# A change to a kernel

A Trainium2 kernel in raw Bass. Each change is traced through the code before it is run; then its result is given, and at the end why.

## The inputs

From the reference program:

~~~python
kernel_name = 'mk_macaron_d1_jaxref_r8_5e2197'
~~~

The reference program's inputs, by name, type and shape:

~~~text
L0_attn_x: float32 [2, 512, 256]
L0_attn_wq: float32 [2048, 256]
L0_attn_wk: float32 [512, 256]
L0_attn_wv: float32 [512, 256]
L0_attn_wo: float32 [256, 2048]
L0_ffn_gate_w: float32 [32, 256]
L0_ffn_Wg: float32 [32, 256, 96]
L0_ffn_Wu: float32 [32, 256, 96]
L0_ffn_Wd: float32 [32, 96, 256]
L0_ffn_cWg: float32 [16, 256, 128]
L0_ffn_cWu: float32 [16, 256, 128]
L0_ffn_cWd: float32 [16, 128, 256]
~~~

## The kernel

This version passes the check below. Parts that the changes do not touch are left out, as marked.

~~~python
import numpy as np
import concourse.bass as bass
from concourse import mybir
from contextlib import ExitStack
P = 128
B, S, D = 2, 512, 256
T = B * S
TT = T // P
SB = S // P
KD = D // P
H, HKV, DH = 16, 4, 128
GROUPS = H // HKV
# ... lines 13 to 28 left out
QUAD_AT = [SEQ.index(E + q) for q in range(SLOT_TILES - E)]
XG, YB, ZB = 4, 4, 6
LAG = 8
HALF = S // 2
# ... lines 33 to 35 left out
def macaron_kernel(nc, x_in, gate, w_exp, w_ch, w_down, w_up_piece, w_down_piece, wq, wk, wv, wo, decay, key_decay, cos, sin, ident, tri, iotas, iota16, out):
# ... lines 37 to 42 left out
    with ctx:
        def sb(name, shape, dt=f32):
            return ctx.enter_context(nc.sbuf_tensor(name, shape, dt))
        def sem(name):
            return ctx.enter_context(nc.semaphore(name))
# ... lines 48 to 55 left out
        xn_sb = sb("xn_sb", [P, TT, D])
        shared = sb("shared", [P, 8 * S + KD * T])
        xnT = shared[:, 8 * S:].rearrange("p (k t) -> p k t", k=KD)
        ident_sb = sb("ident_sb", [P, P])
# ... lines 60 to 98 left out
        slot_r = sb("slot_r", [P, TOP_K, TT], f16)
        grains_up = sb("grains_up", [1, 1], i32)
        n_quads = sb("n_quads", [1, 1], i32)
        grain_ge = sb("grain_ge", [GRAINS, E])
        grain_e = sb("grain_e", [GRAINS, 1])
        grain_e_sb = sb("grain_e_sb", [1, GRAINS], i32)
        ids = sb("ids", [P, QW], i32)
        ids_sum = sb("ids_sum", [P, QW])
        dest_k = sb("dest_k", [P, QW])
        dest_empty = sb("dest_empty", [P, QW])
        dest = sb("dest", [P, QW], i32)
        rot = sb("rot", [P, 2, S])
        cos_sb, sin_sb = rot[:, 0, :], rot[:, 1, :]
        wkv_sb = sb("wkv_sb", [P, 2, KD, DH])
        wk_sb, wv_sb = wkv_sb[:, 0, :, :], wkv_sb[:, 1, :, :]
        wq_all = sb("wq_all", [P, 2, KD, DH])
        wq_sb = [wq_all[:, u, :, :] for u in range(2)]
        wo_all = sb("wo_all", [P, 2, D])
        wo_sb = [wo_all[:, u, :] for u in range(2)]
        decay_all = sb("decay_all", [P, 2, S])
        decay_sb = [decay_all[:, u, :] for u in range(2)]
        rope = shared[:, 4 * S:8 * S].rearrange("p (a s) -> p a s", s=S)
# ... lines 121 to 131 stand in the diff
        key_decay_sb = sb("key_decay_sb", [P, 2 * H])
        oT_all = sb("oT_all", [P, 2 * S])
        oT = [oT_all[:, u * S:(u + 1) * S] for u in range(2)]
        with nc.sbuf_tensor("w_exp_sb", [P, E * EXP_COLS], f32) as w_exp_sb:
# ... lines 136 to 145 stand in the diff
        room = room[:, 2 * KD * T:]
        oT_hi, oT_lo = [[room[:, (2 * a + u) * S:(2 * a + u + 1) * S] for u in range(2)] for a in range(2)]
        room = room[:, 4 * S:]
        w_whole = {("q", u): wq_all[:, u, :, :].rearrange("p k n -> p (k n)") for u in range(2)}
        w_whole |= {("o", u): wo_sb[u] for u in range(2)}
        w_whole |= {("k", 0): wkv_sb[:, 0, :, :].rearrange("p k n -> p (k n)")}
        w_hi, w_lo = [{key: room[:, (a + 5 * b) * D:(a + 5 * b + 1) * D] for a, key in enumerate(w_whole)} for b in range(2)]
        chosen = probs_all[:, 0:TT * TOP_K * E].rearrange("p (t k e) -> p t k e", t=TT, k=TOP_K)
        xg = [decay_all[:, u // 2, (u % 2) * D:(u % 2 + 1) * D] for u in range(XG)]
        xgT = [oT_all[:, u * D:(u + 1) * D].rearrange("p (k t) -> p k t", k=KD) for u in range(2)]
        silu_g = [rot[:, 0, u * WI:(u + 1) * WI] for u in range(2)]
        act = [rot[:, 1, u * WI:(u + 1) * WI] for u in range(2)]
        actT = [wkv_sb[:, u, :, :] for u in range(2)]
        y_sb = [probs_all[:, u * D:(u + 1) * D] for u in range(YB)]
        z_rooms = [kqT[:, 0:2, :].rearrange("p a s -> p (a s)"), kqT[:, 2:4, :].rearrange("p a s -> p (a s)"),
                   rope[:, 0:2, :].rearrange("p a s -> p (a s)"), rope[:, 2:4, :].rearrange("p a s -> p (a s)"),
                   oT_all[:, :], probs_all[:, 0:TOP_K * D]]
        z_sb = [room.rearrange("p (k d) -> p k d", d=D) for room in z_rooms]
        up_piece = [shared[:, j * UP_COLS:(j + 1) * UP_COLS] for j in range(4)]
        down_piece = [shared[:, 4 * UP_COLS + j * DOWN_COLS:4 * UP_COLS + (j + 1) * DOWN_COLS] for j in range(4)]
        hot_r = rope[:, :, :].rearrange("p a s -> p (a s)").bitcast(f16).rearrange("p (k r t) -> p k r t", r=P, t=TT)
        hot_q = v_all[:, :].bitcast(f16).rearrange("p (k q t) -> p k q t", q=QW, t=TT)
        slot_pick = oT_all[:, :].rearrange("p (t k e) -> p t k e", t=TT, k=TOP_K)
        dest_hot = kqT[:, 0, 0:TOP_K * QW].rearrange("p (k q) -> p k q", q=QW)
        bank = [ctx.enter_context(nc.psum_tensor(f"bank{i}", [P, 512], f32)) for i in range(8)]
        xT_ps = [bank[0], bank[1]]
        logit_ps = [bank[2 + i % 6] for i in range(TT)]
        rank_ps, ids_ps, grain_ps = bank[3], bank[5], bank[6]
        h_ps, aT_ps, y_ps = [bank[2], bank[3]], [bank[4], bank[5]], [bank[6], bank[7]]
        o_ps, sc_ps = bank[1], [bank[2], bank[3]]
        res_ps = [bank[4 + i // 2][:, (i % 2) * D:(i % 2 + 1) * D] for i in range(TT)]
# ... lines 177 to 181 left out
        xn_ready, xnT_mm, xnT_copied = sem("xn_ready"), sem("xnT_mm"), sem("xnT_copied")
# ... lines 183 to 190 left out
        w_split_hi, w_split, xnT_split, o_split = sem("w_split_hi"), sem("w_split"), sem("xnT_split"), sem("o_split")
# ... lines 192 to 205 left out
        kv_in, wq_in, wo_in, decay_in = sem("kv_in"), sems("wq_in", 2), sems("wo_in", 2), sems("decay_in", 2)
        kv_copied = sem("kv_copied")
        idle_ready = sem("idle_ready")
        proj_mm, rope_read, roped = sem("proj_mm"), sem("rope_read"), sem("roped")
        scores_mm, masked = sem("scores_mm"), sems("masked", 2)
        v_scaled, q_scaled = sem("v_scaled"), sem("q_scaled")
        pv_mm, o_copied, wo_mm = sem("pv_mm"), sem("o_copied"), sem("wo_mm")
# ... lines 213 to 216 left out
            return n % buffers, n // buffers
        def uses(l, t, s, buffers):
            return (l * SLOT_TILES + t - s + buffers - 1) // buffers
        def skip(eng, l, t, rings):
            for ring in rings:
                for s, signal in enumerate(ring):
                    eng.wait_ge(signal, uses(l, t, s, len(ring)))
                    left = uses(l + 1, 0, s, len(ring)) - uses(l, t, s, len(ring))
                    if left:
                        eng.sem_inc(signal, left)
        def quads_used(eng, l):
            eng.wait_ge(used_ready, l + 1)
            return eng.value_load(n_quads[0:1, 0:1], min_val=0, max_val=SLOT_TILES - E)
        def further_quads(eng, quads, alone, done, t=MIN_TILES):
            if t >= SLOT_TILES:
                done(SLOT_TILES)
                return
            end = min(t + GROUP, SLOT_TILES)
            with eng.If(quads <= t - E):
                done(t)
            with eng.Else():
# ... lines 238 to 261 stand in the diff
            return (kind, 0 if kind == "k" else n % 2)
        split_order = [key for n in range(-1, UNITS) for key in splits(n)]
        order = projections(-1, None)
        for n in range(UNITS):
# ... lines 266 to 272 stand in the diff
            for i in range(TT):
                n = l * TT + i
                if between and i == ZB:
                    between()
                if n >= ZB:
                    sp.wait_ge(x_done, n - ZB + 1)
                sp.dma_start(z_sb[n % ZB], z_dram[l][i * P * TOP_K:(i + 1) * P * TOP_K, :]
                             .rearrange("(p k) d -> p k d", k=TOP_K)).then_inc(z_in[n % ZB], 16)
        def piece_experts(engine, q):
            _, es = nc.values_load_multi_w_load_instructions(
                grain_e_sb[0:1, 4 * q:4 * q + 4], engines=(engine,), min_val=0, max_val=E - 1,
                skip_runtime_bounds_check_because="clamped to E - 1")
            return es
        def stage_up(eng, l, q, es, signal):
            if q >= 1:
                s, n = slot_of(l, QUAD_AT[q - 1])
                eng.wait_ge(h_mm[s], n + 1)
            for j in range(4):
                eng.dma_start(up_piece[j], w_up_piece[bass.ds(es[j], 1), :, :].rearrange("e p n -> p (e n)")).then_inc(signal, 16)
        def stage_down(eng, l, q, es, signal):
            if q >= 1:
# ... lines 294 to 301 left out
                es = piece_experts(mybir.EngineType.SP, q)
                stage_up(sp, l, q, es, up_staged[l])
                stage_down(sp, l, q, es, down_staged[l])
        @block.sync
        def _(sp):
            for i in range(TT):
                sp.dma_start(x_sb[:, i, :], x_in[i * P:(i + 1) * P, :]).then_inc(x_loaded[i], 16)
                if i == 1:
                    sp.dma_start(ident_sb[:], ident[:, :]).then_inc(gate_in, 16)
                    sp.dma_start(gate_sb[:], gate[:, :, :]).then_inc(gate_in, 16)
            sp.dma_start(tri_sb[:], tri[:, :, :]).then_inc(const_in, 16)
            sp.dma_start(iota16_sb[:], iota16[:, :, :]).then_inc(const_in, 16)
            sp.dma_start(iotas_sb[:], iotas[:, :]).then_inc(const_in, 16)
            sp.dma_start(key_decay_sb[:], key_decay[:, :]).then_inc(const_in, 16)
            def load_chunk(c):
                sp.dma_start(w_exp_sb[:, 2 * c * EXP_COLS:2 * (c + 1) * EXP_COLS].rearrange("p (e n) -> p e n", e=2), w_exp[2 * c:2 * c + 2, :, :].rearrange("e p n -> p e n")).then_inc(w_in[c], 16)
                sp.dma_start(w_ch_sb[:, c * CH_COLS:(c + 1) * CH_COLS], w_ch[c, :, :]).then_inc(w_in[c], 16)
                sp.dma_start(w_down_sb[:, c * 2 * D:(c + 1) * 2 * D].rearrange("p (e n) -> p e n", e=2), w_down[2 * c:2 * c + 2, :, :].rearrange("e p n -> p e n")).then_inc(w_in[c], 16)
            for c in range(NCH):
                if c >= NCH - BEHIND:
                    sp.wait_ge(xg_ready[0][max(0, c - (NCH - XG))], 16)
# ... lines 323 to 354 stand in the diff
                             w_exp[2 * c:2 * c + 2, :, :].rearrange("e p n -> p e n")).then_inc(w_reloaded, 16)
            stage_quads(sp, 1)
            load_results(sp, 1)
            for i in range(TT):
                sp.wait_ge(x_done, TT + i + 1)
                sp.dma_start(out[i * P:(i + 1) * P, :], x_sb[:, i, :]).then_inc(out_stored, 16)
            sp.wait_ge(out_stored, 16 * TT)
        def split_lo(pool, key):
            buffer = split_buffer(key)
            pool.wait_ge(w_split_hi, split_order.index(key) + 1)
            nc.gpsimd.tensor_tensor(w_lo[buffer], w_whole[buffer], w_hi[buffer].bitcast(f32),
                                    ALU.subtract).then_inc(w_split, 1)
        def moe_pool(pool, l):
            pool.wait_ge(xn_stored[l], 16 * TT)
            pool.wait_ge(ids_ready, l + 1)
            def gather(t):
                s, n = slot_of(l, t, XG)
                pool.wait_ge(xg_used[s], n)
                pool.indirect_dma_start(out=xg[s], out_offset=None, in_=xn_dram[l][:, :],
                                        in_offset=bass.IndirectOffsetOnAxis(ap=ids[:, SEQ[t]:SEQ[t] + 1], axis=0)
                                        ).then_inc(xg_ready[l][t % XG], 16)
# ... lines 376 to 398 left out
            tiles(0, MIN_TILES)
            quads = quads_used(pool, l)
            for t in range(MIN_TILES - LAG, MIN_TILES):
                scatter(t)
            further_quads(pool, quads, alone, done)
            lag = 0 if l else 5
            for i in range(TT + lag):
                n = l * TT + i
                if i < TT:
                    pool.wait_ge(z_scaled, n + 1)
                    nc.gpsimd.tensor_tensor(x_sb[:, i, :], x_sb[:, i, :], z_sb[n % ZB][:, TOP_K - 1, :], ALU.add).then_inc(x_part, 1)
                if l == 0 and i == TT - 1:
                    for key in splits(-1):
                        split_lo(pool, key)
                if l == 0 and i >= lag:
                    pool.wait_ge(xnT_copied, TT + i - lag + 1)
                    cols = slice((i - lag) * P, (i - lag + 1) * P)
                    nc.gpsimd.tensor_tensor(xnT_lo[:, :, cols], xnT[:, :, cols], xnT_hi[:, :, cols].bitcast(f32),
                                            ALU.subtract).then_inc(xnT_split, 1)
        @block.gpsimd
        def _(pool):
# ... lines 420 to 443 stand in the diff
                        add_rotated(p)
                if n >= 0:
                    for key in splits(n):
                        split_lo(pool, key)
                    for p in projections(n, "behind"):
                        if p in rotated:
                            add_rotated(p)
            moe_pool(pool, 1)
        def split_hi(act_e, key):
            kind, n = key
            if kind == "k":
                act_e.wait_ge(kv_in, (n + 1) * 32)
            else:
                act_e.wait_ge({"q": wq_in, "o": wo_in}[kind][n % 2], (n // 2 + 1) * 16)
# ... lines 458 to 482 stand in the diff
            n = l * TT + i
            act_e.wait_ge(z_in[n % ZB], 16 * (n // ZB + 1))
            z = z_sb[n % ZB][:, TOP_K - 1, :]
            nc.scalar.activation(z, z, ACT.Copy, scale=wgt[:, i, TOP_K - 1:TOP_K]).then_inc(z_scaled, 1)
        def norm_act(act_e, s, beside=None):
            def transposed(i):
                n = s * TT + i
                if s != 1:
                    act_e.wait_ge(xn_ready, n + 1)
                    act_e.dma_start(xn_dram[s // 2][i * P:(i + 1) * P, :], xn_sb[:, i, :]).then_inc(xn_stored[s // 2], 16)
                act_e.wait_ge(xnT_mm, n + 1)
                rows = xT_ps[n % 2][:, 0:D].rearrange("p (k t) -> p k t", k=KD)
                ins = nc.scalar.activation(xnT[:, :, i * P:(i + 1) * P], rows, ACT.Copy)
                if s == 1:
                    ins = nc.scalar.activation(xnT_hi[:, :, i * P:(i + 1) * P], rows, ACT.Copy)
                ins.then_inc(xnT_copied, 1)
            if s >= 1:
                nc.scalar.activation(table_warm[:, s:s + 1], ones_e[:, s:s + 1], ACT.Sqrt)
            if s == 1:
                for i in range(3):
                    scale_results(act_e, 0, i)
            for i in range(TT):
# ... lines 505 to 514 left out
                if s == 1 and i == TT - 3:
                    for key in splits(-1):
                        split_hi(act_e, key)
            for i in range(TT - lag, TT):
                transposed(i)
        def moe_act(act_e, l, beside=None):
# ... lines 521 to 528 left out
            def results_out(t):
                s, n = slot_of(l, t)
                act_e.wait_ge(y_mm[s], n + 1)
                y, _ = slot_of(l, t, YB)
                if t >= YB:
                    act_e.wait_ge(y_scattered[l][t % YB], t // YB * 16)
                nc.scalar.activation(y_sb[y], y_ps[s][:, 0:D], ACT.Copy).then_inc(y_copied, 1)
            def tiles(a, b):
                for t in range(a, b):
                    silu(t)
                    if t >= 2:
                        results_out(t - 2)
            def alone(t):
                silu(t)
                results_out(t)
            def done(t):
                skip(act_e, l, t, [silu_ready, [y_copied]])
            tiles(0, MIN_TILES)
            quads = quads_used(act_e, l)
            results_out(MIN_TILES - 2)
            results_out(MIN_TILES - 1)
            further_quads(act_e, quads, alone, done)
        @block.scalar
# ... lines 552 to 563 stand in the diff
                    scale_values(act_e, n + 1)
                for key in splits(n):
                    split_hi(act_e, key)
                for p in projections(n, "behind"):
                    if p in copied:
                        copy_projected(act_e, p)
                if n == UNITS - 1:
                    for i in range(SB):
                        residual_out(i)
                act_e.wait_ge(pv_mm, n + 1)
                if n >= 2:
                    act_e.wait_ge(wo_mm, n - 1)
                nc.scalar.activation(oT_hi[n % 2], o_ps[:, :], ACT.Copy).then_inc(o_copied, 1)
            def last_residuals():
                for i in range(SB, TT):
                    residual_out(i)
            moe_act(act_e, 1, last_residuals)
            for i in range(TT):
                scale_results(act_e, 1, i)
        def norm_dve(dve, tick, s, beside=None):
            done = {}
            def after(key):
                if key in done:
                    dve.wait_ge(dve_step, done[key])
# ... lines 588 to 628 left out
        def normalise(dve, s, i):
# ... lines 630 to 635 left out
            nc.vector.tensor_scalar(xn_sb[:, i, :], x_sb[:, i, :], mv[:, i, 0:1], rstd[:, i:i + 1],
                                    ALU.subtract, ALU.mult).then_inc(xn_ready, 1)
        def route_dve(dve, tick, link, l):
# ... lines 639 to 667 left out
            link(nc.vector.tensor_tensor_scan(grains_incl[:], ones_e[:], grains[:], 0.0, ALU.mult, ALU.add))
# ... lines 669 to 671 left out
            link(nc.vector.tensor_scalar(moved[:], grains_excl[:], float(GRAIN), float((E - 1) * P), ALU.mult, ALU.add))
            link(nc.vector.scalar_tensor_tensor(slot_moved[:], rank, float(P), moved[:].unsqueeze(1).broadcast_to([P, TT, E]),
                                                ALU.is_ge, ALU.mult))
            link(nc.vector.tensor_tensor(slot_te[:], rank, slot_moved[:], ALU.add))
            link(nc.vector.tensor_tensor(slot_pick, chosen, slot_te[:].unsqueeze(2).broadcast_to([P, TT, TOP_K, E]),
                                         ALU.mult))
# ... lines 678 to 684 left out
            for k in range(TOP_K):
# ... lines 686 to 690 left out
                nc.vector.tensor_tensor(hot_q[:, k, :, :], hot_q[:, k, :, :], tok16[:].unsqueeze(1).broadcast_to([P, QW, TT]),
                                        ALU.mult).then_inc(hot_q_ready, 1)
# ... lines 693 to 700 left out
            link(nc.vector.scalar_tensor_tensor(dest_hot, ids4, 0.0, iota_k.unsqueeze(2).broadcast_to([P, TOP_K, QW]),
                                                ALU.is_gt, ALU.mult))
            nc.vector.scalar_tensor_tensor(dest_empty[:], ids_sum[:], 0.0, dump, ALU.is_equal, ALU.mult)
            link(nc.vector.tensor_reduce(dest_k[:], dest_hot.rearrange("p k q -> p q k"), AX.X, ALU.add))
            link(nc.vector.scalar_tensor_tensor(dest_k[:], ids_sum[:], float(TOP_K), dest_k[:], ALU.mult, ALU.add))
# ... lines 706 to 709 left out
            link(nc.vector.scalar_tensor_tensor(wgt[:], top_exp[:], 0.5, top_sum[:].unsqueeze(2).broadcast_to([P, TT, TOP_K]),
                                                ALU.mult, ALU.mult))
# ... lines 712 to 716 left out
        def experts_dve(dve, l):
# ... lines 718 to 729 left out
            def product(t):
# ... lines 731 to 733 left out
                nc.vector.tensor_tensor(act[s][:, 0:MI], silu_g[s][:, 0:MI], h_ps[s][:, WI:WI + MI], ALU.mult)
                nc.vector.scalar_tensor_tensor(act[s][:, MI:WI], silu_g[s][:, MI:WI], SMALL_SCALE,
                                               h_ps[s][:, WI + MI:2 * WI], ALU.mult, ALU.mult).then_inc(act_ready[s], 1)
# ... lines 737 to 752 left out
            product(MIN_TILES - 1)
            hidden_in(MIN_TILES - 1)
            further_quads(dve, quads, alone, done)
        def combine(dve, l, i, k):
            n = l * TT + i
            if k == 0:
                dve.wait_ge(x_part, n + 1)
            return nc.vector.scalar_tensor_tensor(x_sb[:, i, :], z_sb[n % ZB][:, k, :], wgt[:, i, k:k + 1], x_sb[:, i, :],
                                                  ALU.mult, ALU.add)
        def attention_dve(dve):
            dve.wait_ge(const_in, 16 * (N_CONST + 2))
            def rotate(p):
                if p not in rotated:
                    return
                r = rotated.index(p)
                dve.wait_ge(proj_mm, order.index(p) + 1)
                if r >= 2:
                    dve.wait_ge(roped, r - 1)
                h = DH // 2
                ps = proj_bank[order.index(p)]
                nc.vector.tensor_tensor(rope_a[r % 2], ps[:, :], cos_sb, ALU.mult)
# ... lines 774 to 786 stand in the diff
            def split_output(n):
                dve.wait_ge(o_copied, n + 1)
# ... lines 789 to 797 stand in the diff
                mask(n, 0)
                for p in projections(n, "scores"):
                    rotate(p)
                mask(n, 1)
                for p in projections(n, "behind"):
                    rotate(p)
            return lambda: split_output(UNITS - 1)
        @block.vector
        def _(dve):
            chain = [0]
            def tick(ins):
                chain[0] += 1
                ins.then_inc(dve_step, 1)
                return chain[0]
            def link(ins):
                dve.wait_ge(dve_step, tick(ins))
            nc.vector.memset(idle_ones[:], 1.0).then_inc(idle_ready, 1)
            link(nc.vector.memset(ones_e[:], 1.0))
            norm_dve(dve, tick, 0)
            route_dve(dve, tick, link, 0)
            experts_dve(dve, 0)
# ... lines 819 to 834 left out
        def keep_busy(count):
            for _ in range(count):
                nc.tensor.matmul(bank[7][:, 0:P], idle_ones[:], idle_ones[:], start=True, stop=True)
        def transpose_rows(pe, s, after=None):
            for i in range(TT):
                n = s * TT + i
                pe.wait_ge(xn_ready, n + 1)
                if n >= 2:
                    pe.wait_ge(xnT_copied, n - 1)
                for k in range(KD):
                    ins = nc.tensor.transpose(xT_ps[n % 2][:, k * P:(k + 1) * P], xn_sb[:, i, k * P:(k + 1) * P], ident_sb[:])
# ... lines 846 to 850 left out
        def moe_pe(pe, l):
            def logits(i):
                pe.wait_ge(xnT_copied, 2 * l * TT + i + 1)
# ... lines 854 to 878 left out
            nc.tensor.transpose(grain_ps[0:1, 0:GRAINS], grain_e[:, 0:1], ident_sb[0:GRAINS, 0:GRAINS]).then_inc(grain_e_mm, 1)
# ... lines 880 to 882 left out
            def rows_T(t):
# ... lines 884 to 887 left out
                for k in range(KD):
                    ins = nc.tensor.transpose(xT_ps[s][:, k * P:(k + 1) * P], xg[g][:, k * P:(k + 1) * P], ident_sb[:])
# ... lines 890 to 898 left out
            def staged(t, early, late):
                if SEQ[t] >= MIN_TILES:
                    pe.wait_ge(late[l], 64 * (SEQ[t] - MIN_TILES + 1))
                elif SEQ[t] >= E:
# ... lines 903 to 920 left out
            def act_T(t):
# ... lines 922 to 924 left out
                nc.tensor.transpose(aT_ps[s][0:MI, 0:P], act[s][:, 0:MI], ident_sb[:])
                nc.tensor.transpose(aT_ps[s][:, P:2 * P], act[s][:, MI:WI], ident_sb[:]).then_inc(actT_mm[s], 1)
# ... lines 927 to 942 left out
                    if t >= 3:
                        down(t - 3)
                    if l == 0 and SEQ[t] < E and SEQ[t] % 2 == 0:
                        pe.wait_ge(w_in[SEQ[t] // 2], 48)
                    if l == 1 and t == 0:
                        pe.wait_ge(w_reloaded, 16 * NCH)
                    up(t)
            def alone(t):
                rows_T(t)
                up(t)
                act_T(t)
                down(t)
            def done(t):
                skip(pe, l, t, [xg_used, h_mm, actT_mm, y_mm])
            tiles(0, MIN_TILES)
            quads = quads_used(pe, l)
            act_T(MIN_TILES - 2)
            down(MIN_TILES - 3)
            act_T(MIN_TILES - 1)
            down(MIN_TILES - 2)
            down(MIN_TILES - 1)
# ... lines 964 to 988 stand in the diff
                        for k in range(KD):
                            i = b * SB + t
# ... lines 991 to 1028 stand in the diff
                        pe.wait_ge(q_scaled, n + 1)
# ... lines 1030 to 1049 stand in the diff
                i = 2 * pair
                pe.wait_ge(x_done, i + 2)
                nc.tensor.matmul(bank[4 + pair][:, :], ident_sb[:], x_sb[:, i:i + 2, :], start=True, stop=False, skip_group_check=True)
            def beside(i):
                if i == 2:
                    residual(0)
                if i == 4:
                    residual(1)
                if i == 7:
                    for p in projections(-1, None):
                        project(p)
            transpose_rows(pe, 1, beside)
            for n in range(UNITS):
                scores(n, 0)
                for p in projections(n, "scores"):
                    project(p)
                scores(n, 1)
                if n == 0:
                    residual(3)
                    pe.wait_ge(kv_copied, 1)
                    residual(2)
                if n >= 1:
                    output(n - 1)
                for p in projections(n, "behind"):
                    project(p)
                products(n)
            output(UNITS - 1)
        @block.tensor
        def _(pe):
            pe.wait_ge(idle_ready, 1)
            keep_busy(16)
            pe.wait_ge(gate_in, 32)
            moe_pe(pe, 0)
            attention_pe(pe)
            moe_pe(pe, 1)
def _constants():
    f = np.float32
    half = np.arange(0, DH, 2, dtype=f) / f(DH)
    inv_freq = (f(1.0) / np.power(f(10000.0), half)).astype(f)
    ang = np.arange(S, dtype=f)[:, None] * inv_freq[None, :]
    c, s = np.cos(ang).astype(f).T, np.sin(ang).astype(f).T
    cos = np.concatenate([c, c], 0)
    sin = np.concatenate([s, -s], 0)
    lam = np.exp2(-8.0 * np.arange(1, H + 1, dtype=f) / f(H)).astype(f)
    diff = np.arange(HALF, dtype=f)[None, :] - np.arange(P, dtype=f)[:, None]
    within = np.where(diff[None] >= 0, np.exp(-lam[:, None, None] * np.maximum(diff, 0)[None]), 0.0)
    to_query = np.exp(-lam[:, None, None] * np.arange(1, HALF + 1, dtype=f)[None, None, :]) * np.ones((H, P, 1))
    decay = np.concatenate([within, to_query], 2).astype(f)
    key = (np.arange(P)[:, None, None] + P * np.arange(2)[None, None, :]).astype(f)
    key_decay = np.exp(-lam[None, :, None] * (HALF - 1 - key)).astype(f).reshape(P, 2 * H)
# ... lines 1100 to 1106 left out
    return dict(decay=decay, key_decay=key_decay, cos=cos, sin=sin, ident=ident, tri=tri, iotas=iotas, iota16=iota16)
def kernel(L0_attn_x, L0_attn_wq, L0_attn_wk, L0_attn_wv, L0_attn_wo, L0_ffn_gate_w, L0_ffn_Wg, L0_ffn_Wu, L0_ffn_Wd,
# ... lines 1109 to 1119 left out
    arrays = dict(
# ... lines 1121 to 1126 left out
        wq=contract_first(L0_attn_wq, H), wk=contract_first(L0_attn_wk, HKV), wv=contract_first(L0_attn_wv, HKV),
        wo=np.asarray(L0_attn_wo).reshape(D, H, DH).transpose(1, 2, 0),
# ... lines 1129 to 1131 left out
    for name, a in arrays.items():
        arrays[name] = a = np.ascontiguousarray(a)
        args[name] = nc.dram_tensor(name, a.shape, _mybir.dt.from_np(a.dtype), kind="ExternalInput").ap()
    args["out"] = nc.dram_tensor("out", (T, D), _mybir.dt.float32, kind="ExternalOutput").ap()
    macaron_kernel(nc, **args)
    r = _run(nc, [arrays], core_ids=[0])
    return r.results[0]["out"].reshape(B, S, D)
~~~

## The check

Each version is built for the chip and then run in the instruction-level simulator with its race detector on. The run must end, and the outputs must be finite and agree with the reference within bounds. A version can fail by a data race, a semaphore race, a deadlock, NaN or inf, wrong values, a read of memory that it has not written, or a refusal by the build. The simulator fills memory that was never written with NaN and refuses most reads of bytes that still belong to an earlier tile.

## Change 1, to the kernel above

~~~diff
--- before.py
+++ after.py
@@ -121,11 +121,9 @@
         rope_a, rope_b = [rope[:, u, :] for u in range(2)], [rope[:, 2 + u, :] for u in range(2)]
         kqT = shared[:, 0:4 * S].rearrange("p (a s) -> p a s", s=S)
         v_all = sb("v_all", [P, TT * DH])
-        xn_flat = xn_sb[:, :, :].rearrange("p t d -> p (t d)")
-        kT = [[kqT[:, b, :] for b in range(B)], [xn_flat[:, b * S:(b + 1) * S] for b in range(B)]]
+        kT = [kqT[:, u, :] for u in range(2)]
         qT = [kqT[:, 2 + u, :] for u in range(2)]
-        v_sb = [v_all[:, :].rearrange("p (t d) -> p t d", t=TT),
-                xn_flat[:, B * S:2 * B * S].rearrange("p (t d) -> p t d", t=TT)]
+        v_sb = [v_all[:, u * S:(u + 1) * S].rearrange("p (t d) -> p t d", t=SB) for u in range(2)]
         probs_all = sb("probs_all", [P, TOP_K * D])
         PAIR = HALF + P
         probs = [probs_all[:, c * PAIR:(c + 1) * PAIR] for c in range(2)]
@@ -136,10 +134,9 @@
             pass
         split_sb = sb("split_sb", [P, 2 * KD * T + 4 * S + 10 * D], f32r)
         state_sb = sb("state_sb", [P, E * EXP_COLS - (2 * KD * T + 4 * S + 10 * D)])
-        k_tok = [[state_sb[:, (2 * a + b) * HALF:(2 * a + b + 1) * HALF].rearrange("p (t d) -> p t d", d=DH) for b in range(B)]
-                 for a in range(2)]
-        v_dec, q_dec = [[state_sb[:, (4 + 2 * a + u) * HALF:(5 + 2 * a + u) * HALF] for u in range(2)] for a in range(2)]
-        state = [state_sb[:, 8 * HALF + u * DH:8 * HALF + (u + 1) * DH] for u in range(2)]
+        k_tok = [state_sb[:, u * HALF:(u + 1) * HALF].rearrange("p (t d) -> p t d", d=DH) for u in range(2)]
+        v_dec, q_dec = [[state_sb[:, (2 + 2 * a + u) * HALF:(3 + 2 * a + u) * HALF] for u in range(2)] for a in range(2)]
+        state = [state_sb[:, 6 * HALF + u * DH:6 * HALF + (u + 1) * DH] for u in range(2)]
         room = split_sb[:, :]
         xnT_hi = room[:, 0:KD * T].rearrange("p (k t) -> p k t", k=KD)
         xnT_lo = room[:, KD * T:2 * KD * T].rearrange("p (k t) -> p k t", k=KD)
@@ -238,24 +235,22 @@
                 for u in range(t, end):
                     alone(u)
                 further_quads(eng, quads, alone, done, end)
-        UNITS, GU = H * B, GROUPS * B
+        UNITS, GS = H * B, HKV * B
         def projections(n, place):
-            g, m = n // GU, n % GU
+            G, m = n // GROUPS, n % GROUPS
             if n < 0:
-                return [("q", 0, 0), ("k", 0, 0), ("v", 0, 0), ("v", 0, 1), ("k", 0, 1), ("t", 0, 0)]
+                return [("q", 0), ("k", 0), ("v", 0), ("t", 0)]
             if place == "scores":
-                return [("q", n + 1, (n + 1) % B)] if n + 1 < UNITS else []
-            if g + 1 < HKV and m >= 2:
-                return [("vvkktt"[m - 2], g + 1, m % 2)]
-            return [("t", 0, 1)] if n == 0 else []
+                return [("q", n + 1)] if n + 1 < UNITS else []
+            return [("vkt"[m - 1], G + 1)] if m >= 1 and G + 1 < GS else []
         def splits(n):
             if n < 0:
-                return [("q", 0), ("k", 0)]
-            found = [("o", n // 2)] if n % 2 == 0 else [("q", (n + 3) // 2)] if n + 3 < UNITS else []
-            if n == 0:
-                found.append(("q", 1))
-            if n % GU == 3 and n // GU + 1 < HKV:
-                found.append(("k", n // GU + 1))
+                return [("q", 0), ("k", 0), ("q", 1)]
+            found = [("o", n)]
+            if n + 2 < UNITS:
+                found.append(("q", n + 2))
+            if n % GROUPS == 1 and n // GROUPS + 1 < GS:
+                found.append(("k", n // GROUPS + 1))
             return found
         def split_buffer(key):
             kind, n = key
@@ -266,7 +261,7 @@
             order += projections(n, "scores") + projections(n, "behind")
         rotated = [p for p in order if p[0] in "qk"]
         copied = [p for p in order if p[0] in "vt"]
-        proj_bank = [bank[a] for a in (2, 3, 6, 0, 1)] + [bank[0]] * (len(order) - 5)
+        proj_bank = [bank[a] for a in (2, 3, 6, 1)] + [bank[0]] * (len(order) - 4)
         block = ctx.enter_context(nc.Block())
         def load_results(sp, l, between=None):
             sp.wait_ge(results_stored, l + 1)
@@ -323,32 +318,45 @@
                     sp.wait_ge(w_in[c - DEPTH], 48)
                 load_chunk(c)
             stage_quads(sp, 0)
-            def load_kv(g):
-                if g >= 1:
-                    sp.wait_ge(proj_mm, max(order.index((kind, g - 1, 1)) for kind in "kv") + 1)
-                sp.dma_start(wk_sb, wk[g, :, :]).then_inc(kv_in, 16)
-                sp.dma_start(wv_sb, wv[g, :, :]).then_inc(kv_in, 16)
-            def load_head(h):
-                u = h % 2
-                if h >= 2:
-                    sp.wait_ge(proj_mm, order.index(("q", 2 * (h - 2) + 1, 1)) + 1)
-                sp.dma_start(wq_sb[u], wq[h, :, :]).then_inc(wq_in[u], 16)
-                if h >= 2:
-                    sp.wait_ge(pv_mm, B * (h - 1))
-                sp.dma_start(decay_sb[u], decay[h, :, :]).then_inc(decay_in[u], 16)
-                if h >= 2:
-                    sp.wait_ge(wo_mm, 2 * (h - 1))
-                sp.dma_start(wo_sb[u], wo[h, :, :]).then_inc(wo_in[u], 16)
+            def load_kv(G):
+                if G >= 1:
+                    sp.wait_ge(proj_mm, max(order.index((kind, G - 1)) for kind in "kv") + 1)
+                sp.dma_start(wk_sb, wk[G % HKV, :, :]).then_inc(kv_in, 16)
+                sp.dma_start(wv_sb, wv[G % HKV, :, :]).then_inc(kv_in, 16)
+            def load_q(n):
+                if n >= 2:
+                    sp.wait_ge(proj_mm, order.index(("q", n - 2)) + 1)
+                sp.dma_start(wq_sb[n % 2], wq[n % H, :, :]).then_inc(wq_in[n % 2], 16)
+            def load_decay(n):
+                if n >= 2:
+                    sp.wait_ge(masked[1], n - 1)
+                    sp.wait_ge(q_scaled, n - 1)
+                sp.dma_start(decay_sb[n % 2], decay[n % H, :, :]).then_inc(decay_in[n % 2], 16)
+            def load_o(n):
+                if n >= 2:
+                    sp.wait_ge(wo_mm, n - 1)
+                sp.dma_start(wo_sb[n % 2], wo[n % H, :, :]).then_inc(wo_in[n % 2], 16)
             def first_loads():
                 load_kv(0)
-                load_head(0)
+                load_q(0)
+                load_q(1)
+                load_decay(0)
                 sp.dma_start(cos_sb, cos[:, :]).then_inc(const_in, 16)
                 sp.dma_start(sin_sb, sin[:, :]).then_inc(const_in, 16)
             load_results(sp, 0, first_loads)
-            for h in range(1, H):
-                load_head(h)
-                if h % GROUPS == 1 and h // GROUPS + 1 < HKV:
-                    load_kv(h // GROUPS + 1)
+            load_o(0)
+            load_decay(1)
+            load_q(2)
+            load_kv(1)
+            for n in range(UNITS):
+                if n + 3 < UNITS:
+                    load_q(n + 3)
+                if n + 1 < UNITS:
+                    load_o(n + 1)
+                if n + 2 < UNITS:
+                    load_decay(n + 2)
+                if n % GROUPS == 3 and n // GROUPS + 2 < GS:
+                    load_kv(n // GROUPS + 2)
             sp.wait_ge(wo_mm, UNITS)
             for c in range(NCH):
                 sp.dma_start(w_exp_sb[:, 2 * c * EXP_COLS:2 * (c + 1) * EXP_COLS].rearrange("p (e n) -> p e n", e=2),
@@ -420,24 +428,23 @@
             moe_pool(pool, 0)
             def add_rotated(p):
                 r = rotated.index(p)
-                kind, n, b = p
+                kind, n = p
                 pool.wait_ge(rope_read, r + 1)
                 if kind == "k":
                     if n >= 2:
-                        pool.wait_ge(scores_mm, (n - 1) * GU * 2)
-                    dst = kT[n % 2][b]
+                        pool.wait_ge(scores_mm, (n - 1) * GROUPS * 2)
+                    dst = kT[n % 2]
                 else:
                     if n >= 2:
                         pool.wait_ge(scores_mm, (n - 1) * 2)
                     dst = qT[n % 2]
                 nc.gpsimd.tensor_tensor(dst, rope_a[r % 2], rope_b[r % 2], ALU.add).then_inc(roped, 1)
                 if kind == "q":
-                    h = n // B
                     pool.wait_ge(roped, r + 1)
-                    pool.wait_ge(decay_in[h % 2], (h // 2 + 1) * 16)
+                    pool.wait_ge(decay_in[n % 2], (n // 2 + 1) * 16)
                     if n >= 2:
                         pool.wait_ge(pv_mm, n - 1)
-                    nc.gpsimd.tensor_tensor(q_dec[n % 2], dst[:, HALF:], decay_sb[h % 2][:, HALF:], ALU.mult).then_inc(q_scaled, 1)
+                    nc.gpsimd.tensor_tensor(q_dec[n % 2], dst[:, HALF:], decay_sb[n % 2][:, HALF:], ALU.mult).then_inc(q_scaled, 1)
             for n in range(-1, UNITS):
                 for p in projections(n, "scores"):
                     if p in rotated:
@@ -458,25 +465,25 @@
             buffer = split_buffer(key)
             nc.scalar.activation(w_hi[buffer], w_whole[buffer], ACT.Copy).then_inc(w_split_hi, 1)
         def copy_projected(act_e, p):
-            kind, g, b = p
+            kind, G = p
             act_e.wait_ge(proj_mm, order.index(p) + 1)
             src = proj_bank[order.index(p)]
             if kind == "v":
-                if g >= 2:
-                    act_e.wait_ge(pv_mm, (g - 1) * GU)
-                dst, src = v_sb[g % 2][:, b * SB:(b + 1) * SB, :], src[:, :]
+                if G >= 2:
+                    act_e.wait_ge(pv_mm, (G - 1) * GROUPS)
+                dst, src = v_sb[G % 2], src[:, :]
             else:
-                if g >= 2:
-                    act_e.wait_ge(scores_mm, (g - 1) * GU * 2)
-                dst, src = k_tok[g % 2][b], src[:, 0:HALF]
+                if G >= 2:
+                    act_e.wait_ge(scores_mm, (G - 1) * GROUPS * 2)
+                dst, src = k_tok[G % 2], src[:, 0:HALF]
             nc.scalar.activation(dst, src.rearrange("p (t d) -> p t d", d=DH), ACT.Copy).then_inc(kv_copied, 1)
         def scale_values(act_e, n):
-            g, h, b = n // GU, n // B, n % B
-            act_e.wait_ge(kv_copied, copied.index(("v", g, b)) + 1)
+            G, h = n // GROUPS, n % H
+            act_e.wait_ge(kv_copied, copied.index(("v", G)) + 1)
             if n >= 2:
                 act_e.wait_ge(scores_mm, 2 * (n - 2) + 1)
             for t in range(2):
-                ins = nc.scalar.activation(v_dec[n % 2][:, t * DH:(t + 1) * DH], v_sb[g % 2][:, b * SB + t, :], ACT.Copy,
+                ins = nc.scalar.activation(v_dec[n % 2][:, t * DH:(t + 1) * DH], v_sb[G % 2][:, t, :], ACT.Copy,
                                            scale=key_decay_sb[:, 2 * h + t:2 * h + t + 1])
             ins.then_inc(v_scaled, 1)
         def scale_results(act_e, l, i):
@@ -552,12 +559,11 @@
         def _(act_e):
             moe_act(act_e, 0)
             norm_act(act_e, 1)
-            copy_projected(act_e, ("v", 0, 0))
+            copy_projected(act_e, ("v", 0))
             scale_values(act_e, 0)
-            copy_projected(act_e, ("v", 0, 1))
-            copy_projected(act_e, ("t", 0, 0))
+            copy_projected(act_e, ("t", 0))
             def residual_out(i):
-                act_e.wait_ge(wo_mm, UNITS - 1 if i < SB else UNITS)
+                act_e.wait_ge(wo_mm, H if i < SB else UNITS)
                 nc.scalar.activation(x_sb[:, i, :], res_ps[i], ACT.Copy).then_inc(x2_copied, 1)
             for n in range(UNITS):
                 if n + 1 < UNITS:
@@ -774,13 +780,12 @@
                 nc.vector.tensor_tensor(rope_b[r % 2][0:h, :], ps[h:DH, :], sin_sb[h:DH, :], ALU.mult)
                 nc.vector.tensor_tensor(rope_b[r % 2][h:DH, :], ps[0:h, :], sin_sb[0:h, :], ALU.mult).then_inc(rope_read, 1)
             def mask(n, c):
-                h = n // B
                 if c == 0:
                     dve.wait_ge(pv_mm, n)
-                    dve.wait_ge(decay_in[h % 2], (h // 2 + 1) * 16)
+                    dve.wait_ge(decay_in[n % 2], (n // 2 + 1) * 16)
                 dve.wait_ge(scores_mm, 2 * n + c + 1)
                 for a, b in ((0, HALF), (HALF, PAIR)):
-                    ins = nc.vector.tensor_tensor(probs[c][:, a:b], sc_ps[c][:, a:b], decay_sb[h % 2][:, 0:b - a], ALU.mult)
+                    ins = nc.vector.tensor_tensor(probs[c][:, a:b], sc_ps[c][:, a:b], decay_sb[n % 2][:, 0:b - a], ALU.mult)
                 if c == 0:
                     ins = nc.vector.tensor_copy(state[n % 2], sc_ps[0][:, PAIR:PAIR + DH])
                 ins.then_inc(masked[c], 1)
@@ -789,9 +794,8 @@
                 if n >= 2:
                     dve.wait_ge(wo_mm, n - 1)
                 nc.vector.tensor_tensor(oT_lo[n % 2], o_ps[:, :], oT_hi[n % 2].bitcast(f32), ALU.subtract).then_inc(o_split, 1)
-            rotate(("q", 0, 0))
-            rotate(("k", 0, 0))
-            rotate(("k", 0, 1))
+            rotate(("q", 0))
+            rotate(("k", 0))
             for n in range(UNITS):
                 if n >= 1:
                     split_output(n - 1)
@@ -964,25 +968,22 @@
             further_quads(pe, quads, alone, done)
         def attention_pe(pe):
             def project(p):
-                kind, n, b = p
+                kind, n = p
+                b = n // H if kind == "q" else n // HKV
                 at = order.index(p)
-                if at == 5:
-                    pe.wait_ge(kv_copied, 2)
+                if at in (3, 4):
+                    pe.wait_ge(xnT_copied, 2 * TT)
                 elif at >= 5 and order[at - 1] in copied:
                     pe.wait_ge(kv_copied, copied.index(order[at - 1]) + 1)
                 elif at >= 5:
                     pe.wait_ge(rope_read, rotated.index(order[at - 1]) + 1)
-                else:
+                if kind != "t":
                     pe.wait_ge(xnT_copied, TT + (b + 1) * SB)
-                if kind == "q":
-                    key = ("q", n // B)
-                elif kind == "k":
-                    key = ("k", n)
                 if kind == "t":
-                    pe.wait_ge(roped, rotated.index(("k", n, b)) + 1)
+                    pe.wait_ge(roped, rotated.index(("k", n)) + 1)
                     for t in range(2):
                         cols = slice(t * P, (t + 1) * P)
-                        ins = nc.tensor.transpose(proj_bank[at][:, cols], kT[n % 2][b][:, cols], ident_sb[:])
+                        ins = nc.tensor.transpose(proj_bank[at][:, cols], kT[n % 2][:, cols], ident_sb[:])
                 elif kind == "v":
                     pe.wait_ge(kv_in, (n + 1) * 32)
                     for t in range(SB):
@@ -991,38 +992,35 @@
                             ins = nc.tensor.matmul(proj_bank[at][:, t * DH:(t + 1) * DH], xnT[:, k, i * P:(i + 1) * P], wv_sb[:, k, :],
                                                    start=(k == 0), stop=(k == KD - 1))
                 else:
-                    pe.wait_ge(w_split, split_order.index(key) + 1)
+                    pe.wait_ge(w_split, split_order.index(p) + 1)
                     pe.wait_ge(xnT_split, (b + 1) * SB)
                     hi, lo = [w.rearrange("p (k n) -> p k n", k=KD)
-                              for w in (w_hi[split_buffer(key)], w_lo[split_buffer(key)])]
+                              for w in (w_hi[split_buffer(p)], w_lo[split_buffer(p)])]
                     for k in range(KD):
                         for w, x in ((hi, xnT_hi), (lo, xnT_hi), (hi, xnT_lo)):
                             ins = nc.tensor.matmul(proj_bank[at][:, :], w[:, k, :], x[:, k, b * S:(b + 1) * S],
                                                    start=(k == 0 and w is hi and x is xnT_hi), stop=(k == KD - 1 and x is xnT_lo))
                 ins.then_inc(proj_mm, 1)
             def scores(n, c):
-                g, b = n // GU, n % B
+                G = n // GROUPS
                 if c == 0:
-                    pe.wait_ge(roped, max(rotated.index(("q", n, b)), rotated.index(("k", g, b))) + 1)
+                    pe.wait_ge(roped, max(rotated.index(("q", n)), rotated.index(("k", G))) + 1)
                 pe.wait_ge(masked[c], n)
                 for t in range(2):
                     j = 2 * c + t
-                    ins = nc.tensor.matmul(sc_ps[c][:, t * HALF:t * HALF + HALF - t * P], kT[g % 2][b][:, j * P:(j + 1) * P],
+                    ins = nc.tensor.matmul(sc_ps[c][:, t * HALF:t * HALF + HALF - t * P], kT[G % 2][:, j * P:(j + 1) * P],
                                            qT[n % 2][:, j * P:(c + 1) * HALF], start=True, stop=True)
                 if c == 0:
-                    pe.wait_ge(kv_copied, copied.index(("t", g, b)) + 1)
+                    pe.wait_ge(kv_copied, copied.index(("t", G)) + 1)
                     pe.wait_ge(v_scaled, n + 1)
                     for t in range(2):
-                        ins = nc.tensor.matmul(sc_ps[0][:, PAIR:PAIR + DH], k_tok[g % 2][b][:, t, :], v_dec[n % 2][:, t * DH:(t + 1) * DH],
+                        ins = nc.tensor.matmul(sc_ps[0][:, PAIR:PAIR + DH], k_tok[G % 2][:, t, :], v_dec[n % 2][:, t * DH:(t + 1) * DH],
                                                start=(t == 0), stop=(t == 1))
                 ins.then_inc(scores_mm, 1)
             def products(n):
-                g, b = n // GU, n % B
+                G = n // GROUPS
                 pe.wait_ge(o_split, n)
-                if n == 0:
-                    pe.wait_ge(rope_read, rotated.index(("k", 0, 1)) + 1)
-                if n % GU < B:
-                    pe.wait_ge(kv_copied, copied.index(("v", g, b)) + 1)
+                pe.wait_ge(kv_copied, copied.index(("v", G)) + 1)
                 for c in range(2):
                     pe.wait_ge(masked[c], n + 1)
                     if c == 1:
@@ -1030,20 +1028,19 @@
                         nc.tensor.matmul(o_ps[:, HALF:], state[n % 2], q_dec[n % 2], start=True, stop=False, skip_group_check=True)
                     for t in range(2):
                         j = 2 * c + t
-                        ins = nc.tensor.matmul(o_ps[:, j * P:(c + 1) * HALF], v_sb[g % 2][:, b * SB + j, :],
+                        ins = nc.tensor.matmul(o_ps[:, j * P:(c + 1) * HALF], v_sb[G % 2][:, j, :],
                                                probs[c][:, t * HALF:t * HALF + HALF - t * P],
                                                start=(j == 0), stop=(t == 1), skip_group_check=True)
                 ins.then_inc(pv_mm, 1)
             def output(n):
-                h = n // B
-                key = ("o", h)
+                key = ("o", n)
                 pe.wait_ge(w_split, split_order.index(key) + 1)
                 pe.wait_ge(o_split, n + 1)
                 hi, lo = w_hi[split_buffer(key)], w_lo[split_buffer(key)]
                 for t in range(SB):
                     cols = slice(t * P, (t + 1) * P)
                     for o, w in ((oT_hi, hi), (oT_lo, hi), (oT_hi, lo)):
-                        ins = nc.tensor.matmul(res_ps[(n % B) * SB + t], o[n % 2][:, cols], w, start=False, stop=False,
+                        ins = nc.tensor.matmul(res_ps[(n // H) * SB + t], o[n % 2][:, cols], w, start=False, stop=False,
                                                skip_group_check=True)
                 ins.then_inc(wo_mm, 1)
             def residual(pair):
~~~

### Trace

1. The hunks, in order.
- `kT`, `v_sb`: second buffers move from `xn_flat` into `kqT` and `v_all`.
- `k_tok`, `v_dec`, `q_dec`, `state`: repacked in `state_sb`.
- `projections`, `splits`: unit n becomes batch-major, with head n % 16 and KV group G = n // 4 in 0..7.
- `proj_bank`: banks 2, 3, 6, 1, then 0.
- SP loads: `load_q`, `load_decay`, `load_o` per unit and `load_kv` per G.
- Pool, ACT, DVE: two-field keys and new wait counts.
- `residual_out`: waits for H on batch 0.
- PE: `project`, `scores`, `products`, `output` re-indexed.

2. Shapes. `v_sb[u]` covers `v_all[:, u*512:(u+1)*512]` as 4 × 128, inside 1024 columns. In `state_sb`, `k_tok` uses halves 0–1, `v_dec` 2–3, `q_dec` 4–5 and `state` starts at 1536, ending at 1792. The old layout ended at 2304, so it fits and nothing overlaps.

3. Order list. `order` = q0, k0, v0, t0, q1, q2, v1, q3, k1, q4, t1, q5, ... `rotated` = q0, k0, q1, q2, q3, k1, q4, ...; `copied` = v0, t0, v1, t1, ... DVE rotates q0 and k0, then q(n+1) between the two masks and k behind, which is this order. Pool adds in the same order, starting from n = -1; ACT copies v0, t0, then `behind` items. The counts therefore match.

4. Data mapping. q uses `b = n // H`, k and v use `n // HKV`. For q16, b = 1 and the weight is `wq[0]`; for k4, b = 1 and the weight is `wk[0]`. Unit 16 reads G = 4, `key_decay` column 0 and `decay[0]`, and writes `res_ps[4 + t]`. These agree.

5. Initial banks. Can t0 in bank 1 or q1 in bank 0 overtake the readers of `xT_ps`? `if at in (3, 4): pe.wait_ge(xnT_copied, 2 * TT)` requires all 16 copies. Then `products(0)` writes bank 1: `scores(0, 0)` already waited `kv_copied` >= 2, so t0 has been read. Banks 2 and 3 are reused by scores only after `roped` >= 2, which follows `rope_read` for q0 and k0. Bank 6 (v0) is overwritten by `residual(2)` after `kv_copied` >= 1. Closed.

6. Bank 0 chain. at = 5 (q2) waits `rope_read` >= 3 for q1; at = 6 (v1) waits `rope_read` for q2; at = 7 (q3) waits `kv_copied` >= 3 for v1. Each writer waits for the previous reader.

7. Does `project(t0)` deadlock PE on `roped` >= 2? DVE needs proj_mm 1 and 2, already issued. Pool's q0 also needs `decay_in[0]` >= 16, and `load_decay(0)` is in `first_loads` without a wait. ACT has no need of a later PE instruction here. It proceeds.

8. Early split of q1. `splits(-1)` now has ("q", 1), so ACT in `norm_act` waits `wq_in[1]` >= 16. `load_q(1)` is in `first_loads`, called at i == ZB before the `x_done` wait of that trip, and has no wait. `wq_all` has no alias among the printed views. Pool's `split_lo` follows with `w_split_hi` 1, 2, 3 in the same order.

9. SP order against consumers. Before the loop: `load_o(0)`, `load_decay(1)`, `load_q(2)` (q0 projected), `load_kv(1)` (k0, v0 projected). Trip 0: `load_q(3)` needs q1, projected in PE trip 0; `load_o(1)`; `load_decay(2)` needs `masked[1]` >= 1 and `q_scaled` >= 1.
Middle trip n = 13: `load_q(16)` needs q14 (PE trip 13); `load_o(14)` needs wo_mm >= 13, which is output(12), also PE trip 13; `load_decay(15)` needs unit 13 masked. Unit 15's masks use that decay two trips later. At n = 31 no load remains.
Could PE in trip n need a load held behind a later PE trip? q(n+1) was split in ACT/Pool trip n-1, whose load is in SP trip n-2; `output(n-1)` needs o(n-1), loaded in SP trip n-2, which waits on output(n-3). All earlier work; no cycle.

10. KV timing. k1 is split in trip 1, projected in trip 2, transposed in trip 3 and first read at unit 4. `load_kv(2)` is issued in SP trip 3 and waits for v1 (trip 1) and k1 (trip 2); it is first needed by v2 and the k2 split in trip 5. The last, G = 7, is loaded in trip 23 and used from trip 25.

11. Overwrites of loaded buffers. `load_decay(n)` replaces what unit n-2 used: DVE's final read is closed by `masked[1]` >= n-1, Pool's by `q_scaled` >= n-1. `load_q(n)` waits for projection of q(n-2), which itself waited `w_split`, so both split readers and the matmuls are done; this also protects `w_hi`/`w_lo`. `load_o(n)` does the same through wo_mm >= n-1. For k, one buffer, `load_kv` waits for both k and v of G-1.
These same chains mean that the earlier load's completion precedes the next increment of `wq_in[u]`, `wo_in[u]`, `decay_in[u]` or `kv_in`. The Trainium skill's page on DMA warns that two DMAs in flight on one semaphore can satisfy a partial count; `kv_in` has two, but consumers wait for the full multiple of 32. No semaphore race.

12. Overwrites of computed buffers. For k2, Pool waits `scores_mm` >= 8: units 0–3 have finished with `kT[0]`. For v2, `pv_mm` >= 4 covers units 0–3. For t2, `scores_mm` >= 8 covers `k_tok[0]`. `v_dec` for unit n waits scores_mm 2(n-2)+1, the state matmul of n-2, while q and `q_dec` wait n-2's reads. k2 arrives in trip 6, so these counts are already reachable.

13. Does the last DVE rotate get stuck? q31 is projected in PE trip 30, rotated between masks 30, and added once `scores_mm` >= 60; its `q_dec` then waits `pv_mm` >= 30. Its decay load is SP trip 29, after `masked[1]` >= 30. Closed.

14. Residuals. ACT at n = 31 reads banks 4 and 5 after `wo_mm` >= 16, when outputs 0–15 have completed; outputs 16–31 target banks 6 and 7 only. So PE and ACT are in different banks, which matters because the Trainium skill's PSUM page makes a same-bank, same-quadrant overlap an error. Batch 1 still waits for 32. The matmuls use `start=False` on banks opened by `residual(pair)`, in PE order before output(0).

15. Removed waits. The `rope_read` wait for k(0,1) in `products` protected bank 1, which now holds t0, covered in step 5. The `pv_mm` wait for decay is replaced in step 11. `xn_sb` no longer holds keys, so its next write has fewer readers to pass. The weight reload waits `wo_mm` 32, after `output(31)` has consumed its operands, and earlier products precede it on PE.

16. Operands and engines keep their kinds: no new PSUM access from Pool or DMA, and no new first read without a writer. The riskiest new access is the per-unit decay reload, closed by `sp.wait_ge(masked[1], n - 1)` with `sp.wait_ge(q_scaled, n - 1)`. No fault found; the forecast is a pass, the remaining doubt lying in the left-out lines.

Verdict before the run: it passes the check (chance of passing: 88 in 100).

### Result

The version passed the check. It also gave the right result on a Trainium2 chip.

## Why change 1 passed

A near version failed with a data race:

~~~text
PsumBankConflict: PSUM bank conflict (core 0): PE WRITE(bank0) and the earlier Activation READ(bank0) both use PSUM bank 0, partitions 0-31, and nothing orders them: the earlier instruction is Activation instruction #131 and engine PE is only synchronized with Activation instructions through #129.
Prior Instruction I-5371 : ACT Activation out=[dt.float32r@split_sb_set+768:[[8704, 128], [1024, 2], [1, 128]]] in=[dt.float32@bank0_set:[[512, 128], [1, 256]], 0, 1, 0] func=ActivationFunctionType.Copy  update:S[xnT_copied]++1
[cut]
~~~

From that version to this one:

~~~diff
--- before.py
+++ after.py
@@ -262,5 +262,5 @@
         rotated = [p for p in order if p[0] in "qk"]
         copied = [p for p in order if p[0] in "vt"]
-        proj_bank = [bank[a] for a in (2, 3, 0, 1)] + [bank[0]] * (len(order) - 4)
+        proj_bank = [bank[a] for a in (2, 3, 6, 1)] + [bank[0]] * (len(order) - 4)
         block = ctx.enter_context(nc.Block())
         def load_results(sp, l, between=None):
@@ -972,6 +972,6 @@
                 b = n // H if kind == "q" else n // HKV
                 at = order.index(p)
-                if at == 4:
-                    pe.wait_ge(kv_copied, copied.index(("v", 0)) + 1)
+                if at in (3, 4):
+                    pe.wait_ge(xnT_copied, 2 * TT)
                 elif at >= 5 and order[at - 1] in copied:
                     pe.wait_ge(kv_copied, copied.index(order[at - 1]) + 1)
@@ -1064,4 +1064,5 @@
                 if n == 0:
                     residual(3)
+                    pe.wait_ge(kv_copied, 1)
                     residual(2)
                 if n >= 1:
~~~

The tightest place is the first projections, which PE issues while ACT is still emptying the transpose banks `xT_ps = [bank[0], bank[1]]`. `("v", 0)` starts on `pe.wait_ge(xnT_copied, TT + (b + 1) * SB)`, only 12 of 16 copies; `pe.wait_ge(xnT_copied, n - 1)` in `transpose_rows`, at n = 15, raises what PE has seen to 14.

The near version put it in bank 0. The message names an ACT read of bank 0 writing `split_sb` at element 768. That is 6 × 128, so tile i = 6, n = 14, the last reader of bank 0. Two activations per tile make #131 this read and #129 the copy of n = 13, so PE had seen 14 copies where 15 were needed. The message as cut does not name the PE write, but it is v0's matmul: q1, the next write to bank 0 there, waited for `kv_copied`, which ACT raises only after all 16 copies.

Here `proj_bank = [bank[a] for a in (2, 3, 6, 1)]` sends v0 to bank 6, which is not one of the `xT_ps` banks. t0 in bank 1 and q1 in bank 0 follow `pe.wait_ge(xnT_copied, 2 * TT)`. `residual(2)` cannot overwrite v0 before ACT has copied it: `pe.wait_ge(kv_copied, 1)` states this, and `scores(0, 0)` has already waited for 2. The rule is the message's and the Trainium skill's: accesses by two engines to one PSUM bank and quadrant must be ordered.

The trace in hindsight. The forecast was right. Step 5 decided it: it found the 16-copy wait for t0 and q1 and the `kv_copied` wait before `residual(2)`. It did not ask why v0, which waits for only 12 copies, may start early; its bank 6 is the answer. It also left the earlier readers of bank 6 (`y_ps`) unexamined.

Step 4 is false in a detail: "`key_decay` column 0". `2 * h + t` with h = 0 and t = 0, 1 reads columns 0 and 1.

Step 16 called the decay reload the riskiest access; the near run failed at the bank choice instead. The pass settles the doubt about left-out lines for the simulator; the separate chip result was also right.

To carry over. When projections are moved among PSUM banks that transposes just used, take the number of copies each first write waits for and compare it with the last copy that reads that bank; then check the next writer of the new bank against its reader.
